# A change to a kernel

A Trainium2 kernel in raw Bass for eight cores. Each change is traced through the code before it is run; then its result is given, and at the end why.

## The inputs

From the reference program:

~~~python
kernel_name = 'mk_vit_tower_cls_d2_tok_img512_r4_559c61'
~~~

The reference program's inputs, by name, type and shape, before any split over the cores:

~~~text
x: float32 [8, 32, 32, 29]
cls_tok: float32 [1, 1, 128]
L0_tok_W: float32 [29, 128]
L0_attn_Wq: float32 [128, 512]
L0_attn_Wk: float32 [128, 512]
L0_attn_Wv: float32 [128, 1024]
L0_attn_Wo: float32 [1024, 128]
L0_attn_bo: float32 [128]
L0_attn_gamma: float32 [128]
L0_attn_beta: float32 [128]
L0_ffn_W_q: float32 [128, 1024]
L0_ffn_keys: float32 [8, 64, 2, 64]
L0_ffn_down_embed: float32 [16384, 128]
L0_ffn_up_embed: float32 [16384, 128]
L1_attn_kernel: float32 [3, 128, 128]
L1_ffn_r_w1: float32 [128, 32]
L1_ffn_r_b1: float32 [32]
L1_ffn_r_w2: float32 [32, 3]
L1_ffn_r_b2: float32 [3]
L1_ffn_wq0: float32 [128, 128]
L1_ffn_wk0: float32 [128, 128]
L1_ffn_wv0: float32 [128, 128]
L1_ffn_wo0: float32 [128, 128]
L1_ffn_wq1: float32 [128, 128]
L1_ffn_wk1: float32 [128, 64]
L1_ffn_wv1: float32 [128, 64]
L1_ffn_wo1: float32 [128, 128]
L1_ffn_wq2: float32 [128, 128]
L1_ffn_wk2: float32 [128, 16]
L1_ffn_wv2: float32 [128, 16]
L1_ffn_wo2: float32 [128, 128]
~~~

## The kernel

This version passes the check below. Parts that the changes do not touch are left out, as marked.

~~~python
import math
from contextlib import ExitStack
import numpy as np
import concourse.bass as bass
from concourse import mybir
FP32 = mybir.dt.float32
I32 = mybir.dt.int32
FR = mybir.dt.float32r
ALU = mybir.AluOpType
ACT = mybir.ActivationFunctionType
AX = mybir.AxisListType.X
CORES = 8
IMAGES = 2
SEQ = 1025
F = 29
D = 128
H0, K0 = 8, 64
NE_HEADS, NKEYS, DKEY, TOPK = 8, 64, 64, 16
H1, K1 = 8, 16
KV_OPTS = (8, 4, 1)
RH = D // 4
T = 114
NT = 9
SP = T * NT
CH = 342
NC = SP // CH
LAST = SEQ - (NT - 1) * T
BANK = 512
RUN = [TOPK // (i + 1) for i in range(TOPK)]
START = [sum(RUN[:i]) for i in range(TOPK)]
NCAND = sum(RUN)
SINGLES = next(i for i in range(TOPK) if RUN[i] == 1)
REMOVED = -3.0e38
UNITS = H0 * NT
# ... lines 35 to 76 left out
def post_steps(slot, place):
    found = []
    for g in range(GROUPS - 1):
        k = 3 * (slot - post_slot(g)) + place
# ... lines 81 to 85 left out
def look_steps(slot):
    return [(lt, step) for lt in range(LOOKS_IN) for step in range(len(LOOK_AT)) if tile_slot(lt) + LOOK_AT[step] == slot]
def pool_steps(slot):
    return [(lt, step) for step in (3, 2, 0, 1) for lt in range(LOOKS_IN) if tile_slot(lt) + POOL_AT[step] == slot]
def look_exps(slot):
    return [lt for lt in range(LOOKS_IN) if slot == tile_slot(lt) + 9]
def lookahead_jobs():
    jobs = [(-1, 0, "k", 0, c) for c in range(NC)] + [(-1, 0, "q", 0, 0)] + [(-1, 0, "m", 0, c) for c in range(4)]
    for s in range(STREAM + LAST_SLOTS):
        if s % 3 == 0 and 0 <= s // 3 - 3 < ALL_CHUNKS:
            jobs.append((s, 0, "o", 0, s // 3 - 3))
        for p, slots in enumerate(OWN_KEYS):
            if s in slots[:NC]:
                jobs.append((s, 0, "k", p + 1, slots.index(s)))
# ... lines 100 to 103 left out
        if s % 6 in (2, 4, 5) and 0 <= (s - PEER_KEYS) // 6 < 4:
            jobs.append((s, 0, "k", 4 + (s - PEER_KEYS) // 6, (2, 4, 5).index(s % 6)))
# ... lines 106 to 110 left out
        if s in SETUP_SLOTS:
            jobs.append((s, 2, "w", 0, SETUP_SLOTS.index(s)))
# ... lines 113 to 117 left out
            if s == look_slot(g) + 1 and g < GROUPS_IN:
                jobs.append((s, 2, "d", 0, g))
        for kind, slots in (("e", OWN_WEIGHTS_T), ("u", OWN_EXPERTS), ("y", OWN_TOKENS)):
            if s in slots:
                jobs.append((s, 2, kind, 0, slots.index(s)))
        jobs += [(s, 2, "s", 0, 2 * lt + side) for lt in range(LOOKS_IN + 1) for side in range(2)
                 if s == tile_slot(lt) + 3 * side]
# ... lines 125 to 158 stand in the diff
    return job[2] in "kq"
def pairs_before(i):
    return sum(is_pair(job) for job in JOBS[:i])
def projections_before(i):
    return sum(job[2] in "kqv" for job in JOBS[:i])
def job_of(kind, n, c):
    return next(i for i in range(len(JOBS)) if JOBS[i][2:] == (kind, n, c))
def moves_of(i):
    return 4 if JOBS[i][2] == "k" else 8
def moved_through(i):
    n = pairs_before(i)
    return 16 * sum(moves_of(k) for k in range(i + 1) if is_pair(JOBS[k]) and (n - pairs_before(k)) % STAGED == 0)
def job_bank(i):
    return i if i < FIRST_JOBS else 7
def vit_kernel(nc, x, cls_tok, W, Wq, Wk, Wv, Wo, bo, gamma, beta, W_q, keys, down, up, qkv,
               r_w1, r_b1, r_w2, r_b2, wq, wk, wv, wo, pe, out):
    ctx = ExitStack()
    with ctx:
        def sb(name, shape, dt=FP32):
            return ctx.enter_context(nc.sbuf_tensor(name, shape, dt))
        def signal(name):
            return ctx.enter_context(nc.semaphore(name))
        ps = ctx.enter_context(nc.psum_tensor("ps", [128, 8 * BANK], FP32))
        def banks(first, n, p, w):
            return ps[0:p, first * BANK:(first + n) * BANK].rearrange("p (n w) -> p n w", n=n)[:, :, 0:w]
        ident = sb("ident", [128, 128])
        sum_row = sb("sum_row", [128, 128])
        marks = sb("marks", [128, 3, 2, K1])
# ... lines 187 to 216 left out
        chosen = sb("chosen", [128, 3 * D + 2 * H1 * 4 * K1])
        w_sel = chosen[:, 0:3 * D]
        w_thrice = chosen[:, 3 * D:].rearrange("p (n h r c) -> p n h r c", n=2, h=H1, r=4)
        xnT_look = chosen[:, 0:SP]
        look_qT = chosen[:, 0:NE_HEADS * 2 * DKEY]
        wo_sel = sb("wo_sel", [128, 2, D])
# ... lines 223 to 226 left out
        xnT = sb("xnT", [D, SP])
# ... lines 228 to 247 left out
        stage = sb("stage", [128, 2048])
# ... lines 249 to 273 left out
        o2T = big[:, o:o + 2 * SP].rearrange("p (g s) -> p g s", g=2)
        o += 2 * SP
        p2 = big[0:T, o:o + 8 * CH].rearrange("p (r j q) -> p r j q", r=4, j=2)
        o = max(o + 8 * CH, 2 * SP + NT * D + 4 * SP)
        q4, o = place("q4", o, [128, 4, SP], FR)
        head_rows = (slice(0, 64), slice(64, T))
        k4, o = place("k4", o, [128, 4, SP], FR)
# ... lines 281 to 284 left out
        v2, o = place("v2", o, [T, NT, H1, 32])
        top = sb("top", [T, 2, 2, NE_HEADS, TOPK])
        sims = sb("sims", [T, 2, NE_HEADS * NKEYS])
        cand = stage[0:T, 0:2 * NE_HEADS * NCAND].rearrange("p (r h c) -> p r h c", r=2, h=NE_HEADS)
        left = stage[0:T, 2 * NE_HEADS * NCAND:4 * NE_HEADS * NCAND].rearrange("p (r h c) -> p r h c", r=2, h=NE_HEADS)
# ... lines 290 to 294 left out
        wexpT = stage[0:NCAND, 0:SP]
        value_sb = stage[0:T, 4 * NE_HEADS * NCAND:4 * NE_HEADS * NCAND + 3 * D].rearrange("p (j d) -> p j d", j=3)
# ... lines 297 to 374 left out
        mean_ready = signal("mean_ready")
        r1_ps = signal("r1_ps")
        r1_ready = signal("r1_ready")
        r2_ps = signal("r2_ps")
        route_in = signal("route_in")
        route_exp = signal("route_exp")
# ... lines 381 to 388 stand in the diff
        build_read = signal("build_read")
# ... lines 390 to 395 stand in the diff
        xsum_ready = signal("xsum_ready")
        ksum_ps = signal("ksum_ps")
        s3_ps = signal("s3_ps")
        p3_ready = signal("p3_ready")
        pv3_quad = signal("pv3_quad")
        pads_zero = signal("pads_zero")
        o3_sb = signal("o3_sb")
# ... lines 403 to 413 left out
        def _(sp):
# ... lines 415 to 417 left out
            def load_image(b):
# ... lines 419 to 422 left out
                sp.dma_start(xin[0:LAST, NT - 1, :], xb[T * (NT - 1) - 1:SEQ - 1, :]).then_inc(x_loaded, 16)
# ... lines 424 to 440 left out
            load_late(stage[0:NKEYS, 0:1024].rearrange("k (h c) -> k h c", h=NE_HEADS),
                 keys.rearrange("h k s d -> k h (s d)"))
            for dst, src in ((stage[:, 1024:1152], down), (w_up, up)):
# ... lines 444 to 458 left out
            def move_keys(i, pair, c):
                if pair >= 4:
                    sp.wait_ge(score_ps, 2 * PHASE + 6 * (pair - 4) + 6)
                for j, rows in enumerate((low, high)):
                    to = (2 * pair % H0 + j, slice(CH * c, CH * (c + 1)))
                    move(i, k_all[low, to[0], to[1]], pair_high, rows)
                    move(i, k_all[high, to[0], to[1]], pair_rest, rows)
            def move_queries(i, pair):
                if pair >= 2:
                    sp.wait_ge(score_ps, 6 * (pair - 1))
                for j, rows in enumerate((low, high)):
                    for half in (low, high):
                        move(i, q_high[half, 2 * (pair % 2) + j, :], pair_high, rows)
                        move(i, q_rest[half, 2 * (pair % 2) + j, :], pair_rest, rows)
            for i, (_, _, kind, pair, c) in enumerate(JOBS):
# ... lines 474 to 479 left out
            def load_routes():
                sp.wait_ge(routes_free, 1)
                for i, nkv in enumerate(KV_OPTS):
                    sp.dma_start(w_all[:, i, 0:D], wq[i]).then_inc(routes_loaded, 16)
                    for hh in range(H1):
                        kv = hh * nkv // H1
                        for first, w in ((D, wk), (2 * D, wv)):
                            sp.dma_start(w_all[:, i, first + K1 * hh:first + K1 * (hh + 1)],
                                         w[i][:, kv * K1:(kv + 1) * K1]).then_inc(routes_loaded, 16)
                        sp.dma_start(wo_all[32 * (hh % 4):32 * (hh % 4) + K1, i, hh // 4, :],
                                     wo[i][hh * K1:(hh + 1) * K1, :]).then_inc(routes_loaded, 16)
            def finish():
                for c in range(NC):
                    first, end = 3 * c, min(3 * c + 3, NT - 1)
                    sp.wait_ge(ring_read, through_ring("out", c, 0))
                    sp.dma_start(out[T * first:T * end, :].rearrange("(t p) d -> p t d", p=T),
                                 y[:, first:end, :]).then_inc(stored, 16)
                sp.dma_start(out[T * (NT - 1):SEQ, :], y[0:LAST, NT - 1, :]).then_inc(stored, 16)
# ... lines 498 to 500 left out
        ROUTE_LOADS = 16 * len(KV_OPTS) * (1 + 3 * H1)
        @block.gpsimd
        def _(pool):
# ... lines 504 to 508 left out
            nc.gpsimd.memset(mring[:, :, SEQ:SP], 0.0).then_inc(pool_setup, 1)
# ... lines 510 to 512 left out
            nc.gpsimd.affine_select(out=sum_row[:].rearrange("p (j c) -> p j c", c=32),
                                    in_=sum_row[:].rearrange("p (j c) -> p j c", c=32),
                                    compare_op=ALU.not_equal, fill=1.0, base=-K1,
                                    pattern=[[-32, 4], [0, 32]], channel_multiplier=1)
            for n, (first, width) in enumerate(((2 * K1, K1), (K1, K1), (3 * K1, 2))):
                nc.gpsimd.affine_select(out=marks[:, n, :, 0:width], in_=marks[:, n, :, 0:width],
# ... lines 519 to 558 left out
            def add_values(cc):
                image, c, _ = block_of(cc)
# ... lines 561 to 576 left out
            def lookup_after():
                for t in range(LOOKS_IN, TILES + 2):
# ... lines 579 to 586 left out
                    if t == LOOKS_IN + 3:
                        link(nc.gpsimd.memset(v2[:], 0.0))
                        nc.gpsimd.memset(v2[:, :, :, K1:K1 + 1], 1.0).then_inc(pads_zero, 1)
            stream()
            pool.wait_ge(pv_done, ALL_CHUNKS)
            nc.gpsimd.memset(p1ring[:, :, SEQ:SP], 0.0).then_inc(p1_pads, 1)
# ... lines 593 to 601 left out
        def _(act):
            def copy(dst, src):
                return nc.scalar.activation(dst, src, ACT.Copy)
            def normed_T(k, dst, first):
                act.wait_ge(xnT_ps[k], 1)
                copy(dst[:].rearrange("p (c w) -> p c w", c=NC), banks(first, 3, D, CH)).then_inc(xnT_ready[k], 1)
            def summed_T(k, n):
# ... lines 609 to 614 left out
                copy(xnT[:, SEQ:SP], ps[:, (NC - 1) * BANK + SEQ - last_:(NC - 1) * BANK + CH]).then_inc(xnT_ready[k], 1)
            def patches(n):
                act.wait_ge(xT_ps, n)
                copy(xinT.rearrange("p (c w) -> p c w", c=NC), banks(0, 3, F, CH)).then_inc(xT_ready, 1)
            def sims_out(n):
# ... lines 620 to 622 left out
                copy(sims[:, n % 2, :], ps[0:T, 7 * BANK:8 * BANK]).then_inc(sim_sb, 1)
# ... lines 624 to 631 left out
            def look_tokens(g):
                act.wait_ge(tokens_ps, NC + g + 1)
                c = g % NC
                copy(xnT_look[:, CH * c:CH * (c + 1)], ps[:, 7 * BANK:7 * BANK + CH]).then_inc(tokens_sb, 1)
# ... lines 636 to 638 left out
            def weights_T(n):
                act.wait_ge(wexpT_ps, n)
                copy(wexpT.rearrange("p (c w) -> p c w", c=NC), banks(3, 3, NCAND, CH)).then_inc(wexpT_sb, 1)
            def stream():
                def values_out(cc):
                    at = 3 * cc % UNITS
# ... lines 645 to 652 left out
                def high_part(i):
                    _, _, kind, n, c = JOBS[i]
# ... lines 655 to 658 left out
                    if kind == "m":
                        act.wait_ge(fuse_ps, c + 1)
                        dst = (w_vT[:], w_vo[:])[c // 2][:, 4 * (c % 2):4 * (c % 2) + 4, :]
                        bank = ps[:, job_bank(i) * BANK:(job_bank(i) + 1) * BANK]
                        copy(dst.rearrange("p h n -> p (h n)"), bank).then_inc(fuse_sb, 1)
# ... lines 664 to 666 left out
                    if kind == "t":
                        act.wait_ge(tokens_ps, c + 1)
                        copy(xnT_peer[:, CH * c:CH * (c + 1)], ps[:, 7 * BANK:7 * BANK + CH]).then_inc(tokens_sb, 1)
# ... lines 670 to 674 left out
                    if kind == "e":
                        act.wait_ge(own_wexpT_ps, c + 1)
                        copy(xnT[0:NCAND, CH * c:CH * (c + 1)],
# ... lines 678 to 681 left out
                    if kind == "y":
                        act.wait_ge(xnT_ps[2], c + 1)
                        copy(xnT[:, CH * c:CH * (c + 1)], ps[:, 7 * BANK:7 * BANK + CH]).then_inc(xnT_ready[2], 1)
                        return
                    if kind == "w":
# ... lines 687 to 690 left out
                        copy(dst, ps[:, 7 * BANK:7 * BANK + dst.shape[1]]).then_inc(setup_sb, 1)
                        return
                    act.wait_ge(job_ps, projections_before(i) + 1)
                    bank = ps[:, job_bank(i) * BANK:(job_bank(i) + 1) * BANK]
                    if kind == "v":
                        if n >= H0:
                            act.wait_ge(pv_done, 2 * H0 + n - H0 + 1)
                        copy(v_all[:, n % H0, 3 * c:3 * c + 3, :].rearrange("p t d -> p (t d)"),
                             bank[0:T, 0:3 * D]).then_inc(high_done, 1)
                    else:
                        staged = pairs_before(i)
                        if staged >= STAGED:
                            earlier = next(k for k in range(i) if is_pair(JOBS[k]) and pairs_before(k) == staged - STAGED)
                            act.wait_ge(moved[staged % STAGED], moved_through(earlier))
                        copy(pair_high[:, staged % STAGED, :], bank[:, 0:CH]).then_inc(high_done, 1)
                for i in jobs_at(-1, 0):
                    high_part(i)
                for s in range(STREAM + LAST_SLOTS):
                    if s < STREAM:
# ... lines 710 to 712 left out
                        copy(ring[:, s % 2, :].rearrange("p (c w) -> p c w", c=NC),
                             banks(0, 3, T, CH)).then_inc(score_sb, 1)
# ... lines 715 to 717 left out
                    if 0 <= u < STREAM:
                        act.wait_ge(masked, u + 1)
                        nc.scalar.activation(mring[:, u % 3, 0:SEQ], mring[:, u % 3, 0:SEQ], ACT.Exp,
# ... lines 721 to 723 left out
                    if (s - 8) % 3 == 0 and 0 <= c < ALL_CHUNKS:
# ... lines 725 to 727 left out
                        copy(oT[:, c % 2, :], ps[:, 6 * BANK:6 * BANK + CH]).then_inc(oT_ready, 1)
# ... lines 729 to 731 left out
                    if 0 <= u < STREAM:
# ... lines 733 to 737 left out
                        copy(dst[:, :, :, T * j:T * (j + 1)],
                             banks(3, 3, T, CH).rearrange("p i (k q) -> p i k q", k=3)).then_inc(probT_sb, 1)
# ... lines 740 to 745 left out
            def second_projections():
                act.wait_ge(q1_ps, 1)
                nc.scalar.activation(q1T.rearrange("p (c w) -> p c w", c=NC), banks(0, 3, D, CH),
                                     ACT.Copy, scale=0.125).then_inc(q1_act, 1)
                act.wait_ge(q1_ps, 2)
                copy(k1T.rearrange("p (c w) -> p c w", c=NC), banks(3, 3, D, CH)).then_inc(k1_ready, 1)
                act.wait_ge(q1_ps, 3)
                copy(v1.rearrange("p (c j) d -> p c (j d)", c=NC), banks(0, 3, T, 3 * D)).then_inc(q1_act, 1)
            def look_and_attend():
                left = TILES - LOOKS_IN
                for s in range(NT + 1):
                    u = s - 1
                    if 0 <= u:
# ... lines 759 to 761 left out
                        copy(pt1[:, u % 2, :, :].rearrange("p (i k) q -> p i (k q)", i=NC),
                             banks(3, 3, T, CH)).then_inc(p1T_sb, 1)
                    if s < NT:
# ... lines 765 to 767 left out
                        nc.scalar.activation(p1ring[:, s % 2, 0:SEQ], ps[0:T, 0:SEQ], ACT.Exp,
# ... lines 769 to 780 left out
            def routed_setup():
# ... lines 782 to 785 left out
                for i, (kind, g, c) in enumerate(BUILDS):
# ... lines 787 to 789 left out
                    dst = qk_high[:, "qk".index(kind), CH * c:CH * (c + 1)]
                    src = ps[:, i % BUILD_BANKS * BANK:i % BUILD_BANKS * BANK + CH]
                    if kind == "q":
                        copy(dst, src).then_inc(build_high, 1)
                    else:
                        nc.scalar.activation(dst, src, ACT.Identity, bias=mark[:, 2:3],
                                             scale=1.0).then_inc(build_high, 1)
# ... lines 797 to 803 stand in the diff
                        kk = LAST if m % NT == NT - 1 else T
                        for n in (2 * m, 2 * m + 1):
# ... lines 806 to 812 stand in the diff
            def load(dst, src):
                NLOAD[0] += 16
                act.dma_start(dst, src).then_inc(loaded, 16)
            load(w_vo[:], Wv.rearrange("m (h d) -> m h d", h=H0))
            load(bo_t[:], bass.AP(bo.tensor, 0, [[0, T], [1, D]]))
            load(w_o0[:], Wo.rearrange("(h d) n -> d h n", h=H0))
            patches(1)
            patches(2)
            normed_T(0, xnT, 3)
# ... lines 822 to 827 left out
            copy(w_qT, ps[:, 7 * BANK:7 * BANK + D]).then_inc(q1_act, 1)
# ... lines 829 to 833 left out
        def _(dve):
            dve.wait_ge(pool_setup, 2)
            nc.vector.tensor_copy(rank[:], rank_i[:])
            nc.vector.reduce_max(mark[:], marks[:].rearrange("p n j c -> p n (j c)"),
                                 axis=AX).then_inc(dve_setup, 1)
# ... lines 839 to 887 left out
            def row_max(first, dst):
                return nc.vector.tensor_reduce(dst, ps[0:T, first:first + SEQ], axis=AX, op=ALU.max, negate=True)
            def beside_stream(s):
# ... lines 891 to 895 left out
                elif 0 <= s - RSTD_SLOT < RSTD_STEPS:
                    link(rstd_step(s - RSTD_SLOT, LN_EPS))
                elif 0 <= s - NORM_SLOT < NT:
# ... lines 899 to 902 left out
                elif s == TOKENS_SLOT + 5:
# ... lines 904 to 922 left out
            def own_step(s, place):
                if s == OWN_WEIGHTS and place == 0:
                    expert_weights(1)
                elif s in OWN_ADDS and place == 0:
                    c = OWN_ADDS.index(s)
# ... lines 928 to 931 left out
                elif s - 1 in OWN_ADDS and place == 1:
                    c = OWN_ADDS.index(s - 1)
# ... lines 934 to 984 left out
            def stream():
# ... lines 986 to 995 left out
                for s in range(STREAM + LAST_SLOTS):
                    early = s // 3 - 2
                    if s % 3 == 0 and SCALED <= early < ALL_CHUNKS:
                        at = 3 * early % UNITS
                        dve.wait_ge(prob_ready, 3 * early + 3)
                        nc.vector.reciprocal(rrec[:, at:at + 3], rowsum[:, at:at + 3]).then_inc(over_sums_ready, 1)
# ... lines 1002 to 1011 left out
                    if s % 3 == 0 and 0 <= cc < SCALED:
                        at = 3 * cc % UNITS
# ... lines 1014 to 1053 left out
            def best_of_tile(t):
                after = [0, 0]
                for half in range(3):
                    for side in range(2):
# ... lines 1058 to 1062 left out
                        else:
                            dve.wait_ge(dve_seq, after[side])
# ... lines 1065 to 1096 left out
            def over_heads(n):
                dve.wait_ge(wnorm_ready, n + 1)
                nc.vector.reduce_sum(wexp[:, n // NT, n % NT, :], prob_of(n).rearrange("p h c -> p c h"),
                                     axis=AX).then_inc(heads_added, 1)
# ... lines 1101 to 1163 left out
            def add_attended():
# ... lines 1165 to 1175 left out
                link(nc.vector.tensor_scalar(rs[0:LAST, NT - 1:NT], ps[0:LAST, 7 * BANK + NT - 1:7 * BANK + NT],
                                             -1.0, None, ALU.mult))
                nc.vector.reduce_max(small[0:T, 2:3], rs, axis=AX).then_inc(rs_part, 1)
                dve.wait_ge(rs_all, 1)
                link(nc.vector.scalar_tensor_tensor(eq, rs, small[0:T, 4:5], rank[:], ALU.is_equal, ALU.mult))
                nc.vector.reduce_max(small[0:T, 3:4], eq, axis=AX).then_inc(rs_part, 1)
# ... lines 1182 to 1188 left out
            def routed_setup():
                dve.wait_ge(xnT_ready[4], 2)
                nc.vector.tensor_scalar(small[:, 9:10], token_sums[:, 1, 0:1], token_sums[:, 1, 1:2], 1.0 / SEQ,
# ... lines 1192 to 1198 left out
                link(nc.vector.reduce_max(small[0:1, 12:13], lg, axis=AX))
# ... lines 1200 to 1203 left out
                link(nc.vector.reduce_max(small[0:1, 12:13], lg, axis=AX))
# ... lines 1205 to 1219 left out
                choose(w_sel, [w_all[:, i, :] for i in range(3)])
                for n, scale in enumerate((1.0 / math.sqrt(K1), 1.0)):
                    src = w_sel[:, D * n:D * (n + 1)].rearrange("p (h a c) -> p h a c", h=H1, a=1)
                    last = nc.vector.tensor_scalar(w_thrice[:, n, :, 0:3, :], src.broadcast_to([D, H1, 3, K1]),
                                                   scale, None, ALU.mult)
                last.then_inc(wsel_ready, 1)
                for i, (kind, g, c) in enumerate(BUILDS):
                    dve.wait_ge(build_high, i + 1)
                    part = slice(CH * c, CH * (c + 1))
                    sign = q_sign if kind == "q" else k_sign
                    nc.vector.scalar_tensor_tensor(
# ... lines 1231 to 1250 stand in the diff
                p, c = stage // NC, stage % NC
                tiles = slice(6 * c, 6 * c + 6)
                def of(v):
                    return v[:].rearrange("p (g n) -> p g n", g=4)[:, 2 * p:2 * p + 2, tiles]
                thirds = third_max.rearrange("p (g n) c -> p g n c", g=4)[:, 2 * p:2 * p + 2, tiles, :]
                link(nc.vector.tensor_reduce(of(rowmax), thirds, axis=AX, op=ALU.min))
                link(nc.vector.tensor_copy(of(max_high), of(rowmax)))
                heads = mpad[:, 2 * p:2 * p + 2, 3 * c:3 * c + 3, :].rearrange("p g t (j m) -> p g (t j) m", j=2)
# ... lines 1259 to 1276 stand in the diff
                                            ALU.add).then_inc(ring_read, 1)
                elif kind == "sum":
                    over = small[0:T, 20:20 + 3 * 4]
                    nc.vector.reciprocal(over, bank[0:T, 0:3 * 4]).then_inc(ring_read, 1)
                    dve.wait_ge(ring_read, r + 1)
                    nc.vector.tensor_copy(over_sums.rearrange("p (n c) -> p n c", c=32),
                                          over.rearrange("p (n a) -> p n a", a=1).broadcast_to([T, 12, 32])
                                          ).then_inc(over_ready, 1)
                elif kind == "norm":
                    part = (slice(None), n // NC, slice(CH * (n % NC), CH * (n % NC + 1)))
                    nc.vector.tensor_tensor(o2T[part], o2T[part], bank[:, 0:CH], ALU.mult).then_inc(ring_read, 1)
                else:
                    tiles = (slice(None), slice(3 * n, 3 * n + 3), slice(None))
                    nc.vector.tensor_tensor(y[tiles].rearrange("p t d -> p (t d)"), bank[0:T, 0:3 * D],
                                            h[tiles].rearrange("p t d -> p (t d)"), ALU.add).then_inc(ring_read, 1)
            def first_tokens(dst, n):
                dve.wait_ge(tok_ready, n)
                nc.vector.tensor_tensor(wide(dst), banks(0, 3, T, 3 * D), wide(base), ALU.add).then_inc(tok_read, 1)
# ... lines 1295 to 1308 left out
            link(nc.vector.tensor_tensor(wide(h_new), banks(3, 3, T, 3 * D), wide(h_new), ALU.add))
# ... lines 1310 to 1317 left out
        def _(pe_):
            def mm(out_, lhsT, rhs, start=True, stop=True):
                return nc.tensor.matmul(out_, lhsT, rhs, start=start, stop=stop)
            def look_weights(c):
# ... lines 1322 to 1326 left out
                if c < 2:
                    for n in range(4):
                        at = (4 * c + n) * 128
                        last = nc.tensor.transpose(ps[:, first + n * 128:first + (n + 1) * 128],
                                                   look_q[:, at:at + 128], ident[:])
                elif c == 2:
                    for hh in range(NE_HEADS):
                        last = nc.tensor.transpose(ps[:, first + hh * NKEYS:first + (hh + 1) * NKEYS],
                                                   stage[0:NKEYS, hh * 128:(hh + 1) * 128], ident[0:NKEYS, 0:NKEYS])
                elif c == 3:
                    last = nc.tensor.transpose(ps[:, first:first + NCAND], stage[0:NCAND, 1024:1152],
                                               ident[0:NCAND, 0:NCAND])
                else:
                    rows = slice(DKEY * (c - 4), DKEY * (c - 3))
                    for hh in range(NE_HEADS):
                        last = mm(ps[:, first + hh * NKEYS:first + (hh + 1) * NKEYS],
                                  look_qT[rows, hh * 128:(hh + 1) * 128], look_keysT[rows, hh * NKEYS:(hh + 1) * NKEYS])
                last.then_inc(setup_ps, 1)
            def three_chunks(first, lhsT, rhs):
                for c in range(NC):
                    last = mm(ps[0:lhsT.shape[1], (first + c) * BANK:(first + c) * BANK + CH], lhsT,
                              rhs[:, CH * c:CH * (c + 1)])
                return last
            def tokens_T(src, width, first=0):
                for t in range(NT):
                    at = (first + t // 3) * BANK + (t % 3) * T
                    last = nc.tensor.transpose(ps[0:width, at:at + T], src[:, t, :], ident[0:T, 0:T])
                return last
            def by_token(first, xT_, rhs):
                for t in range(NT):
                    at = (first + t // 3) * BANK + (t % 3) * D
                    last = mm(ps[0:T, at:at + D], xT_[:, T * t:T * (t + 1)], rhs)
# ... lines 1359 to 1370 left out
            def similarities(n):
                t, side = n // 2 % NT, n % 2
                mm(ps[0:T, 7 * BANK:8 * BANK], xnT_look[:, T * t:T * (t + 1)],
# ... lines 1374 to 1379 left out
            def fuse_weights(i, c):
# ... lines 1381 to 1383 left out
                for n in range(4):
# ... lines 1385 to 1388 left out
                    else:
                        last = mm(dst, w_vT[:, hh, :], w_o0[:, hh, :])
                last.then_inc(fuse_ps, 1)
            def stream():
                def wait_bank(i):
# ... lines 1394 to 1397 left out
                    elif kind == "o":
# ... lines 1399 to 1421 left out
                def own_job(kind, c):
# ... lines 1423 to 1430 left out
                    elif kind == "u":
                        pe_.wait_ge(own_wexpT_sb, c + 1)
                        for t in tiles:
                            last = mm(ps[0:T, first + D * (t % 3):first + D * (t % 3 + 1)],
                                      xnT[0:NCAND, T * t:T * (t + 1)], w_up[:])
# ... lines 1436 to 1442 left out
                def job(i):
                    _, _, kind, n, c = JOBS[i]
                    if i >= FIRST_JOBS:
                        wait_bank(i)
                    if kind == "o":
                        pe_.wait_ge(oT_ready, c + 1)
                        for j in range(3):
                            at = 7 * BANK + j * D
                            last = nc.tensor.transpose(ps[0:T, at:at + D], oT[:, c % 2, T * j:T * (j + 1)], ident[:])
# ... lines 1452 to 1473 left out
                    bank = ps[:, job_bank(i) * BANK:(job_bank(i) + 1) * BANK]
                    if kind == "v":
                        if (n, c) == (0, 0):
                            pe_.wait_ge(fuse_sb, 4)
                        src = xnT_peer if n >= H0 else xnT
                        for j in range(3):
                            t = 3 * c + j
                            last = mm(bank[0:T, j * D:(j + 1) * D], src[:, T * t:T * (t + 1)], w_vo[:, n % H0, :])
                    elif kind == "k":
                        p = n % 4
                        src = xnT_peer if n >= 4 else xnT
                        last = mm(bank[:, 0:CH], w_k0[:, 2 * K0 * p:2 * K0 * (p + 1)], src[:, CH * c:CH * (c + 1)])
                    else:
                        image, c, head = block_of(2 * n)
                        src = xnT_peer if image else xnT
                        last = mm(bank[:, 0:CH], w_q0[:, K0 * head:K0 * (head + 2)], src[:, CH * c:CH * (c + 1)])
# ... lines 1490 to 1494 left out
                for s in range(STREAM + LAST_SLOTS):
                    if s < STREAM:
# ... lines 1497 to 1505 left out
                        for n, q_part in enumerate((q_high, q_rest)):
                            for c in range(NC):
                                last = mm(ps[0:T, c * BANK:c * BANK + CH],
# ... lines 1509 to 1514 left out
                    if 0 <= cc < ALL_CHUNKS:
# ... lines 1516 to 1523 left out
                        for kt in range(3 * j, 3 * j + 3):
                            last = mm(ps[:, 6 * BANK:6 * BANK + CH], v_all[:, head, kt, :],
                                      pt_whole[:, cc % 2, CH * kt:CH * (kt + 1)],
                                      start=(kt == 0), stop=(kt == NT - 1))
# ... lines 1528 to 1532 left out
                    if 0 <= u < STREAM:
# ... lines 1534 to 1536 left out
                        for kt in range(NT):
                            at = (3 + kt // 3) * BANK + (kt % 3) * T
                            last = nc.tensor.transpose(ps[0:T, at:at + T], mring[:, u % 3, T * kt:T * (kt + 1)],
                                                       ident[0:T, 0:T])
                        last.then_inc(probT_ps, 1)
                    for i in jobs_at(s, 2):
                        job(i)
            def values(m):
                gc, kt = m // NT, m % NT
# ... lines 1546 to 1556 stand in the diff
            def look_hidden(g):
                for j in range(3):
                    t = 3 * (g % NC) + j
                    at = 7 * BANK + j * NCAND
                    last = mm(ps[0:T, at:at + NCAND], xnT_look[:, T * t:T * (t + 1)], w_down[:])
                last.then_inc(hexp_ps, 1)
            def look_tokens(g):
# ... lines 1564 to 1571 left out
            def second_projections():
                pe_.wait_ge(xnT_ready[2], NC)
                three_chunks(0, w_a1[:, 0, :], xnT).then_inc(q1_ps, 1)
                three_chunks(3, w_a1[:, 1, :], xnT).then_inc(q1_ps, 1)
                pe_.wait_ge(q1_act, 1)
                by_token(0, xnT, w_a1[:, 2, :]).then_inc(q1_ps, 1)
                pe_.wait_ge(q1_act, 2)
            def look_and_attend():
                left = TILES - LOOKS_IN
                pe_.wait_ge(k1_ready, 1)
                for s in range(NT + 2):
                    if s < NT:
                        if s >= 1:
                            pe_.wait_ge(p1_ready, s)
                        for c0, c1 in ((0, 512), (512, 1024), (1024, SEQ)):
                            last = mm(ps[0:T, c0:c1], q1T[:, T * s:T * (s + 1)], k1T[:, c0:c1])
                        last.then_inc(s1_ps, 1)
                    u = s - 1
                    if 0 <= u < NT:
# ... lines 1591 to 1595 left out
                        for kt in range(NT):
                            at = (3 + kt // 3) * BANK + (kt % 3) * T
                            last = nc.tensor.transpose(ps[0:T, at:at + T], p1ring[:, u % 2, T * kt:T * (kt + 1)],
# ... lines 1599 to 1601 left out
                    if 0 <= u < NT:
# ... lines 1603 to 1605 left out
                        for kt in range(NT):
                            last = mm(ps[0:T, 6 * BANK:6 * BANK + D], pt1[:, u % 2, kt, :], v1[:, kt, :],
                                      start=(kt == 0), stop=(kt == NT - 1))
# ... lines 1609 to 1626 left out
            def row_sums():
# ... lines 1628 to 1631 left out
                mm(ps[:, 6 * BANK:6 * BANK + 1], w_a1[:, 1, :], small[:, 8:9]).then_inc(ksum_ps, 1)
                pe_.wait_ge(ksum_ready, 1)
                pe_.wait_ge(q1_act, 3)
                mm(ps[:, 6 * BANK:6 * BANK + 1], w_qT, small[:, 6:7]).then_inc(ksum_ps, 1)
                pe_.wait_ge(ksum_ready, 2)
                for t in range(NT):
                    last = mm(ps[0:T, 7 * BANK + t:7 * BANK + t + 1], xnT[:, T * t:T * (t + 1)], small[:, 7:8])
                last.then_inc(rs_ps, 1)
            def routed_setup():
                normed_T(4, 0)
                pe_.wait_ge(mean_ready, 1)
                mm(ps[0:RH, 6 * BANK:6 * BANK + 1], rw1[:], small[:, 9:10]).then_inc(r1_ps, 1)
                pe_.wait_ge(r1_ready, 1)
                mm(ps[0:1, 7 * BANK:7 * BANK + 3], small[0:RH, 10:11], rw2[:]).then_inc(r2_ps, 1)
                pe_.wait_ge(onehot, 1)
                mm(ps[:, 6 * BANK:6 * BANK + 3], ones1[:], small[0:1, 50:53]).then_inc(onehot_ps, 1)
                pe_.wait_ge(wsel_ready, 1)
                for i, (kind, g, c) in enumerate(BUILDS):
                    if i >= BUILD_BANKS:
                        pe_.wait_ge(build_read, i - BUILD_BANKS + 1)
                    w = w_thrice[:, "qk".index(kind), 2 * g:2 * g + 2, :, :].rearrange("p h r c -> p (h r c)")
                    mm(ps[:, i % BUILD_BANKS * BANK:i % BUILD_BANKS * BANK + CH], w,
# ... lines 1654 to 1678 stand in the diff
                        last = nc.tensor.transpose(bank[:, T * i:T * (i + 1)], mpad[:, n, 3 * c + i, :], ident[0:T, 0:T])
                elif kind == "sum":
                    pe_.wait_ge(o3_sb, n + 1)
                    heads = sum_row[:].rearrange("p (j c) -> p j c", c=32)[:, :, 0]
                    for i in range(3):
                        t = 3 * (n % NC) + i
                        last = mm(bank[0:T, 4 * i:4 * i + 4], o2T[:, n // NC, T * t:T * (t + 1)], heads)
                elif kind == "norm":
                    pe_.wait_ge(over_ready, n + 1)
                    for i in range(3):
                        last = nc.tensor.transpose(bank[:, T * i:T * (i + 1)], stage[0:T, 128 * i:128 * (i + 1)],
                                                   ident[0:T, 0:T])
                else:
                    pe_.wait_ge(ring_read, through_ring("norm", NC + n, 0))
                    for i in range(3):
                        t = 3 * n + i
                        for g in range(2):
                            last = mm(bank[0:T, D * i:D * (i + 1)], o2T[:, g, T * t:T * (t + 1)], wo_sel[:, g, :],
# ... lines 1697 to 1725 stand in the diff
            patches(2)
            normed_T(0, 3)
            pe_.wait_ge(tok_read, 2)
            pe_.wait_ge(loaded, NLOAD[0])
            stream()
            second_projections()
            look_and_attend()
# ... lines 1733 to 1741 left out
def position_table():
    position = np.arange(2 * (SEQ - 1), dtype=np.float32)[:, None]
    div_term = np.exp(np.arange(0, D, 2, dtype=np.float32) * (-math.log(10000.0) / D))
    pe = np.zeros((2 * (SEQ - 1), D), dtype=np.float32)
# ... lines 1746 to 1748 left out
    table[1:SEQ] = pe[:SEQ - 1]
    return table
def kernel(**inputs):
# ... lines 1752 to 1760 left out
    out = nc.dram_tensor("out", (SEQ, D), FP32, kind="ExternalOutput").ap()
    a = [aps[n] for n in _INS]
    last = a[19:]
# ... lines 1764 to 1769 left out
~~~

## The check

Each version is built for the chip and then run in the instruction-level simulator with its race detector on. The run must end, and the outputs must be finite and agree with the reference within bounds. A version can fail by a data race, a semaphore race, a deadlock, NaN or inf, wrong values, a read of memory that it has not written, or a refusal by the build. The simulator fills memory that was never written with NaN and refuses most reads of bytes that still belong to an earlier tile.

## Change 1, to the kernel above

~~~diff
--- before.py
+++ after.py
@@ -125,34 +125,45 @@
     return jobs
 JOBS = lookahead_jobs()
 FIRST_JOBS = sum(job[0] < 0 for job in JOBS)
-def ring_items():
-    def maxima(stage):
-        p, c = stage // NC, stage % NC
-        units = [(g * NT + t) * 2 + j for g in (2 * p, 2 * p + 1) for t in range(3 * c, 3 * c + 3) for j in range(2)]
-        return [("max", n, part) for n in units for part in range(NC)]
-    items = [(-1,) + item for item in maxima(0)]
-    for stage in range(STAGES2):
-        after = maxima(stage + 1) if stage + 1 < STAGES2 else []
-        slot = max(NT * stage - 2, -1)
-        items += [(slot,) + item for item in after[:AHEAD]]
-        items += [(slot, "shift", g, stage % NC) for g in (2 * (stage // NC), 2 * (stage // NC) + 1)]
-        later = after[AHEAD:]
-        items += [(NT * stage + k * (NT - 2) // len(later),) + item for k, item in enumerate(later)]
-    items += [(min(NT * (n + 1) + 2, QUADS + 1), "sum", n, 0) for n in range(STAGES2)]
-    items += [(min(NT * (n + 1) + 3, QUADS + 1), "norm", n, 0) for n in range(STAGES2)]
-    items += [(min(NT * (NC + c + 1) + 4, QUADS + 1), "out", c, 0) for c in range(NC)]
-    return sorted(items, key=lambda item: item[0])
+def maxima(stage):
+    p, c = stage // NC, stage % NC
+    return [("max", g * NT + t, part) for g in (2 * p, 2 * p + 1) for t in range(3 * c, 3 * c + 3) for part in range(NC)]
+def shift(stage, n):
+    return [("shift", 2 * (stage // NC) + n, stage % NC)] if stage < STAGES2 else []
+def slot_items(m):
+    stages = [maxima(stage) for stage in range(STAGES2)] + [[], []]
+    items = []
+    if m < 0:
+        for k, item in enumerate(stages[0]):
+            items += [item] + ([("v", k // 6, 0)] if k % 6 == 5 else [])
+        ahead = stages[1][:AHEAD]
+        return items + ahead[:2] + shift(0, 0) + ahead[2:3] + shift(0, 1) + ahead[3:]
+    stage, r = m // NT, m % NT
+    if m < QUADS:
+        own = stages[stage + 1][AHEAD + 2 * r:AHEAD + 2 * r + 2] if r < 7 else stages[stage + 2][2 * r - 14:2 * r - 12]
+        items += [("score", 2 * m, 0)] + own[:1] + [("score", 2 * m + 1, 0)]
+        items += (shift(stage + 1, 1) if r == 8 else []) + own[1:]
+    if 1 <= m <= QUADS:
+        items += [("values", m - 1, 0)]
+    items += shift(stage + 1, 0) if r == 7 else []
+    items += [("sum", n, 0) for n in range(STAGES2) if m == min(NT * (n + 1) + 2, QUADS + 1)]
+    items += [("norm", n, 0) for n in range(STAGES2) if m == min(NT * (n + 1) + 3, QUADS + 1)]
+    return items + [("out", c, 0) for c in range(NC) if m == min(NT * (NC + c + 1) + 4, QUADS + 1)]
 AHEAD = 4
 STAGES2 = 2 * NC
 PASS1 = 4 * NT * 2
 QUADS = 2 * NC * NT
-RING = ring_items()
+PLAN = [item for m in range(-1, QUADS + 2) for item in slot_items(m)]
+PAIRED = [item for item in PLAN if item[0] in ("max", "score")]
+RING = [item for item in PLAN if item[0] not in ("max", "score", "values")]
 BUILDS = [(kind, g, c) for g in range(4) for kind in "qk" for c in range(NC)]
 BUILD_BANKS = 5
 def through_ring(*item):
-    return 1 + next(r for r in range(len(RING)) if RING[r][1:] == item)
-def items_at(slot):
-    return [r for r, item in enumerate(RING) if item[0] == slot]
+    return 1 + RING.index(item)
+def paired_before(k, kind):
+    return sum(item[0] == kind for item in PAIRED[:k])
+def pair_banks(*item):
+    return 2 * (PAIRED.index(item) % 3)
 def jobs_at(slot, place):
     return [i for i, job in enumerate(JOBS) if job[:2] == (slot, place)]
 def is_pair(job):
@@ -381,8 +392,6 @@
         onehot = signal("onehot")
         onehot_ps = signal("onehot_ps")
         wsel_ready = signal("wsel_ready")
-        v2_ps = signal("v2_ps")
-        v2_ready = signal("v2_ready")
         build_ps = signal("build_ps")
         over_ready = signal("over_ready")
         build_high = signal("build_high")
@@ -390,6 +399,8 @@
         m_ready = signal("m_ready")
         ring_ps = signal("ring_ps")
         ring_read = signal("ring_read")
+        max_ps = signal("max_ps")
+        max_read = signal("max_read")
         routes_free = signal("routes_free")
         routes_loaded = signal("routes_loaded")
         thrice_zero = signal("thrice_zero")
@@ -797,7 +808,7 @@
             def result_chunk(gc):
                 g, c = gc // NC, gc % NC
                 act.wait_ge(pv3_quad, (gc + 1) * NT)
-                copy(o2T[:, g, CH * c:CH * (c + 1)], ps[:, 4 * BANK:4 * BANK + CH]).then_inc(o3_sb, 1)
+                copy(o2T[:, g, CH * c:CH * (c + 1)], ps[:, 6 * BANK:6 * BANK + CH]).then_inc(o3_sb, 1)
             def routed_attention():
                 for m in range(QUADS + 1):
                     if m < QUADS:
@@ -806,7 +817,7 @@
                             act.wait_ge(s3_ps, n + 1)
                             if n >= 4:
                                 act.wait_ge(pv3_quad, n // 2 - 1)
-                            nc.scalar.activation(p2[0:kk, n % 4, :, :], banks(2 * (n % 2), 2, kk, CH),
+                            nc.scalar.activation(p2[0:kk, n % 4, :, :], banks(pair_banks("score", n, 0), 2, kk, CH),
                                                  ACT.Exp).then_inc(p3_ready, 1)
                     if m > 0 and m % NT == 0:
                         result_chunk(m // NT - 1)
@@ -1231,20 +1242,14 @@
                         (q4 if kind == "q" else k4)[0:T, g, part], qk_high[0:T, "qk".index(kind), part].bitcast(FP32),
                         sign[0:T, :], ps[0:T, i % BUILD_BANKS * BANK:i % BUILD_BANKS * BANK + CH],
                         ALU.mult, ALU.add).then_inc(build_read, 1)
-                for r, item in enumerate(RING):
-                    ring_step(r, *item[1:])
-                    if item[1:] == ("shift", 0, 0):
-                        routed_values()
+                for item in PLAN:
+                    if item[0] == "max":
+                        pair_max(*item[1:])
+                    elif item in RING:
+                        ring_step(*item)
+                    if item == ("shift", 3, NC - 1):
                         choose(wo_sel[:].rearrange("p g n -> p (g n)"),
                                [wo_all[:, i, :, :].rearrange("p g n -> p (g n)") for i in range(3)])
-            def routed_values():
-                dve.wait_ge(pads_zero, 1)
-                dve.wait_ge(v2_ps, NC)
-                for c in range(NC):
-                    last = nc.vector.tensor_copy(
-                        v2[:, 3 * c:3 * c + 3, :, 0:K1],
-                        ps[0:T, c * BANK:c * BANK + 3 * D].rearrange("p (t h c) -> p t h c", t=3, h=H1))
-                last.then_inc(v2_ready, 1)
             over_sums = stage[0:T, 0:3 * 128]
             third_max = stage[0:T, SP + CH:SP + CH + NC * PASS1].rearrange("p (n c) -> p n c", c=NC)
             def stage_max(stage):
@@ -1259,18 +1264,26 @@
                 nc.vector.tensor_copy(heads[:, :, :, 3 * K1], of(max_high).bitcast(FP32))
                 nc.vector.tensor_tensor(heads[:, :, :, 3 * K1 + 1], of(rowmax), of(max_high).bitcast(FP32),
                                         ALU.subtract).then_inc(m_ready, 1)
-            def ring_step(r, kind, n, c):
+            def pair_max(u, part):
+                k = paired_before(PAIRED.index(("max", u, part)), "max")
+                width = min(CH, SEQ - CH * part)
+                dve.wait_ge(max_ps, k + 1)
+                nc.vector.tensor_reduce(third_max[:, 2 * u:2 * u + 2, part],
+                                        banks(pair_banks("max", u, part), 2, T, width), axis=AX, op=ALU.max,
+                                        negate=True).then_inc(max_read, 1)
+                g, t = u // NT, u % NT
+                if (g % 2, t % 3, part) == (1, 2, NC - 1):
+                    dve.wait_ge(max_read, k + 1)
+                    stage_max(g // 2 * NC + t // 3)
+            def ring_step(kind, n, c):
+                r = RING.index((kind, n, c))
                 dve.wait_ge(ring_ps, r + 1)
-                bank = ps[:, (5 + r % 3) * BANK:(6 + r % 3) * BANK]
-                if kind == "max":
-                    width = min(CH, SEQ - CH * c)
-                    last = nc.vector.tensor_reduce(third_max[:, n, c:c + 1], bank[0:T, 0:width], axis=AX, op=ALU.max,
-                                                   negate=True)
-                    last.then_inc(ring_read, 1)
-                    g, t, j = n // (2 * NT), n // 2 % NT, n % 2
-                    if (g % 2, t % 3, j, c) == (1, 2, 1, NC - 1):
-                        dve.wait_ge(ring_read, r + 1)
-                        stage_max(g // 2 * NC + t // 3)
+                bank = ps[:, 7 * BANK:8 * BANK]
+                if kind == "v":
+                    dve.wait_ge(pads_zero, 1)
+                    nc.vector.tensor_copy(v2[:, 3 * n:3 * n + 3, :, 0:K1],
+                                          bank[0:T, 0:3 * D].rearrange("p (t h c) -> p t h c", t=3, h=H1)
+                                          ).then_inc(ring_read, 1)
                 elif kind == "shift":
                     part = slice(CH * c, CH * (c + 1))
                     nc.vector.tensor_tensor(q4[0:T, n, part], bank[0:T, 0:CH], q4[0:T, n, part].bitcast(FP32),
@@ -1546,11 +1559,11 @@
                 kk = LAST if kt == NT - 1 else T
                 pe_.wait_ge(p3_ready, 2 * m + 2)
                 if m == 0:
-                    pe_.wait_ge(v2_ready, 1)
+                    pe_.wait_ge(ring_read, through_ring("v", NC - 1, 0))
                 if kt == 0 and gc >= 1:
                     pe_.wait_ge(o3_sb, gc)
                 for j in range(4):
-                    last = mm(ps[32 * j:32 * j + 32, 4 * BANK:4 * BANK + CH],
+                    last = mm(ps[32 * j:32 * j + 32, 6 * BANK:6 * BANK + CH],
                               v2[0:kk, kt, 4 * (gc // NC) + j, :], p2[0:kk, 2 * (m % 2) + j // 2, j % 2, :],
                               start=(kt == 0), stop=(kt == NT - 1))
                 last.then_inc(pv3_quad, 1)
@@ -1654,25 +1667,37 @@
                        xnT[:, CH * c:CH * (c + 1)]).then_inc(build_ps, 1)
                 pe_.wait_ge(build_read, len(BUILDS))
                 pe_.wait_ge(pads_zero, 1)
-                for r in items_at(-1):
-                    ring_item(r)
-                    if r % 6 == 5 and r // 6 < NC:
-                        for t in range(r // 6 * 3, r // 6 * 3 + 3):
-                            at = t // 3 * BANK + t % 3 * D
-                            last = mm(ps[0:T, at:at + D], xnT[:, T * t:T * (t + 1)], w_sel[:, 2 * D:3 * D])
-                        last.then_inc(v2_ps, 1)
-            def in_thirds(items, split):
-                a, b = (len(items) // 3, 2 * len(items) // 3) if split else (0, 0)
-                return items[:a], items[a:b], items[b:]
-            def ring_item(r):
-                _, kind, n, c = RING[r]
-                if r >= 3:
-                    pe_.wait_ge(ring_read, r - 2)
-                bank = ps[:, (5 + r % 3) * BANK:(6 + r % 3) * BANK]
-                if kind == "max":
-                    g, t, j = n // (2 * NT), n // 2 % NT, n % 2
-                    rows = head_rows[j]
-                    last = mm(bank[0:T, 0:CH], q4[rows, g, T * t:T * (t + 1)], k4[rows, g, CH * c:CH * (c + 1)])
+            def pair_free(k):
+                if k >= 3 and PAIRED[k - 3][0] == "max":
+                    pe_.wait_ge(max_read, paired_before(k - 2, "max"))
+                elif k >= 3:
+                    pe_.wait_ge(p3_ready, paired_before(k - 2, "score"))
+            def pair_max(u, part):
+                pair_free(PAIRED.index(("max", u, part)))
+                g, t, first = u // NT, u % NT, pair_banks("max", u, part)
+                for j, rows in enumerate(head_rows):
+                    at = (first + j) * BANK
+                    last = mm(ps[0:T, at:at + CH], q4[rows, g, T * t:T * (t + 1)], k4[rows, g, CH * part:CH * (part + 1)])
+                last.then_inc(max_ps, 1)
+            def pair_scores(n):
+                gc, kt = n // 2 // NT, n // 2 % NT
+                g, c, first = 2 * (gc // NC) + n % 2, gc % NC, pair_banks("score", n, 0)
+                kk = LAST if kt == NT - 1 else T
+                pair_free(PAIRED.index(("score", n, 0)))
+                pe_.wait_ge(ring_read, through_ring("shift", g, c))
+                for j, rows in enumerate(head_rows):
+                    at = (first + j) * BANK
+                    last = mm(ps[0:kk, at:at + CH], k4[rows, g, T * kt:T * kt + kk], q4[rows, g, CH * c:CH * (c + 1)])
+                last.then_inc(s3_ps, 1)
+            def ring_item(kind, n, c):
+                r = RING.index((kind, n, c))
+                if r >= 1:
+                    pe_.wait_ge(ring_read, r)
+                bank = ps[:, 7 * BANK:8 * BANK]
+                if kind == "v":
+                    for i in range(3):
+                        t = 3 * n + i
+                        last = mm(bank[0:T, D * i:D * (i + 1)], xnT[:, T * t:T * (t + 1)], w_sel[:, 2 * D:3 * D])
                 elif kind == "shift":
                     pe_.wait_ge(m_ready, n // 2 * NC + c + 1)
                     for i in range(3):
@@ -1697,29 +1722,15 @@
                                       start=(g == 0), stop=(g == 1))
                 last.then_inc(ring_ps, 1)
             def routed_attention():
-                for m in range(QUADS + 2):
-                    thirds = in_thirds(items_at(m), m < QUADS)
-                    if m < QUADS:
-                        gc, kt = m // NT, m % NT
-                        c = gc % NC
-                        pe_.wait_ge(ring_read, through_ring("shift", 2 * (gc // NC) + 1, c))
-                        kk = LAST if kt == NT - 1 else T
-                        for n in (2 * m, 2 * m + 1):
-                            if n >= 2:
-                                pe_.wait_ge(p3_ready, n - 1)
-                            for j in range(2):
-                                g = 2 * (gc // NC) + n % 2
-                                at = (2 * (n % 2) + j) * BANK
-                                rows = head_rows[j]
-                                last = mm(ps[0:kk, at:at + CH], k4[rows, g, T * kt:T * kt + kk],
-                                          q4[rows, g, CH * c:CH * (c + 1)])
-                            last.then_inc(s3_ps, 1)
-                            for r in thirds[n - 2 * m]:
-                                ring_item(r)
-                    if 1 <= m <= QUADS:
-                        values(m - 1)
-                    for r in thirds[2]:
-                        ring_item(r)
+                for item in PLAN:
+                    if item[0] == "max":
+                        pair_max(*item[1:])
+                    elif item[0] == "score":
+                        pair_scores(item[1])
+                    elif item[0] == "values":
+                        values(item[1])
+                    else:
+                        ring_item(*item)
             pe_.wait_ge(pool_setup, 2)
             patches(1)
             pe_.wait_ge(tok_read, 1)
~~~

### Trace

1. Hunks in order, without judgement.
 - The schedule is rebuilt. `ring_items` becomes `slot_items`, `PLAN`, `PAIRED` and `RING`. Score and max work rotates over three bank pairs (0-1, 2-3, 4-5), and every other ring item uses bank 7.
 - Signals `v2_ps` and `v2_ready` go; `max_ps` and `max_read` come.
 - ACT: `result_chunk` reads bank 6, and exp reads `pair_banks("score", n, 0)`.
 - DVE: the loop walks `PLAN`. `routed_values` becomes ring kind "v". `choose(wo_sel...)` moves from after `("shift", 0, 0)` to after `("shift", 3, NC - 1)`. `pair_max` reduces two banks at once.
 - PE: `values` accumulates in bank 6. `pair_free`, `pair_max`, `pair_scores` and a one-bank `ring_item` are new, and `routed_attention` walks `PLAN`.

2. Is every maximum in `PLAN` exactly once? `maxima(stage)` has 2·3·3 = 18 items.
 - Slot -1 emits stage 0's 18 and stage 1's first 4.
 - For r = 0..6, `stages[stage + 1][4 + 2r : 6 + 2r]` gives items 4..17. For r = 7 and 8, `stages[stage + 2]` gives items 0..3.
 - Stages 6 and 7 are the two empty lists, and the largest index used is 5+2 = 7. The count is complete.

3. Pair banks. Item k uses pair k % 3, and `pair_free` waits for the reader of item k-3.
 - If that item is a max, the count is `paired_before(k - 2, "max")`, which includes item k-3. DVE increments `max_read` once per max, in queue order.
 - If it is a score, `p3_ready` is used and ACT increments it in the same score order.
 - k = 3 waits for `max_read >= 1`. In the last stage only scores remain, so score 2m waits for exp 2m-3.
 - The first three pairs reach banks 0-5 after `pe_.wait_ge(build_read, len(BUILDS))`, which covers build banks 0-4. Bank 5 already took the first ring item of the old code at this same point. The j = 0 and j = 1 row tiles write different banks. No collision follows.

4. Can the exp wait close a cycle? Exp n waits for `pv3_quad >= n//2 - 1`.
 - Exp 4 needs `values(0)`, which PE issues in slot 1, before score 4.
 - At m = 9 PE issues scores 18 and 19, then `values(8)`, which needs `p3_ready >= 18`. ACT then runs `result_chunk(0)`, which needs `pv3_quad >= 9`.
 - `values(9)` in slot 10 waits for `o3_sb >= 1`, and the copy before it reads bank 6. In slot 54 `values(53)` feeds result chunk 5, and sum 5 in slot 55 waits for `o3_sb >= 6`. These close without a cycle.

5. Reduction shapes. The input is [114, 2, width] with width 342, 342, 341. The output `third_max[:, 2 * u:2 * u + 2, part]` is [114, 2]. The old index `(g * NT + t) * 2 + j` equals 2u + j, so `stage_max` finds the same cells. `dve.wait_ge(max_read, k + 1)` precedes its read. VectorE takes one PSUM tensor input here, which is legal.

6. Ring in one bank. PE waits for `ring_read >= r` before item r, and DVE follows the same order in `PLAN`. "v" items 0..2 fall after maxima 5, 11 and 17. `values(0)` waits for `through_ring("v", NC - 1, 0)`, which replaces `v2_ready`. The wait on `pads_zero` stays on both engines. Shift (0,0) needs `m_ready >= 1`, and DVE produces it after max 17. Scores 0 and 1 wait for shifts (0,0) and (1,0). Writing `q4` on DVE follows its `max_ps` waits, so the matmul reads of that part are done.

7. The moved `choose(wo_sel...)`. Which slot holds `("shift", 3, NC - 1)`? `shift(stage, n)` gives g = 2·(stage//3) + n and c = stage % 3, so g = 3, c = 2 means stage 5, n = 1. It is emitted by `shift(stage + 1, 1) if r == 8` with stage 4, that is m = 4·9 + 8 = 44.

8. Who reads `wo_sel`? The "out" item on PE does: `o2T[:, g, T * t:T * (t + 1)], wo_sel[:, g, :]`. Its slots are min(9·(3 + c + 1) + 4, 55): out 0 at 40, out 1 at 49, out 2 at 55. Out 0 therefore comes before the DVE choice at slot 44.

9. Could a wait hold out 0 until the choice? Out 0 waits for the previous ring item and for `through_ring("norm", NC + 0, 0)`. Norm 3 is at slot min(9·4 + 3, 55) = 39. Neither follows shift (3,2). In the old code the choice stood after shift (0,0), ahead of all norm increments on DVE, so that same wait covered it. Now it does not.

10. Is this a race? DVE reaches the choice only after `ring_step("out", 0, 0)`, which waits for `ring_ps` from out 0's last matmul. The read is thus strictly before the write, on every schedule. It is a deterministic early read, neither unordered nor a deadlock.

11. What bytes does out 0 read? `wo_sel = sb("wo_sel", [128, 2, D])` is its own allocation. The only writer printed is `choose`. Whether lines 223 to 226 lay another view over it is left out. With the printed lines the bytes are unwritten, filled with NaN. The matmul sums over all 128 rows, so bank 7's three tiles become NaN. DVE adds `h` and stores `y[:, 0:3, :]`, which `finish` sends to `out`.

12. Other effects of the late choice. `wo_all`'s location and the columns `choose` reads are left out, so overlap with `p2`, `o2T` or `small[0:T, 20:32]` cannot be decided here. Out 1 and out 2 come after slot 44 and are ordered by their norm waits.

13. Weighing. Bank rotation, counts and ordering close. The certain fault is out 0 in slot 40 reading `wo_sel` before slot 44 fills it. NaN in the first 342 output rows is the likely first symptom. A report as an unwritten read is the near alternative, and finite wrong values would need an unseen earlier alias of `wo_sel`.

Verdict before the run: it produces NaN or inf (chance of passing: 4 in 100).

### Result

The version read memory that it had not written, or went out of bounds.

~~~text
RuntimeError: Attempt to read data for sbuf tensor wo_sel (id: 34) accessed memory that's uninitialized
~~~

## Trying a fix

Steps 8 to 11 already found this fault: the refused read of `wo_sel` is that of `("out", 0, 0)` in slot 40, while `choose` writes it after `("shift", 3, NC - 1)` in slot 44. The choice must precede norm 3 on DVE, the increment that out 0 awaits. After `("shift", 0, 0)` it also keeps its former order before the exponentials.

~~~diff
--- before.py
+++ after.py
@@ -1248,5 +1248,5 @@
                     elif item in RING:
                         ring_step(*item)
-                    if item == ("shift", 3, NC - 1):
+                    if item == ("shift", 0, 0):
                         choose(wo_sel[:].rearrange("p g n -> p (g n)"),
                                [wo_all[:, i, :, :].rearrange("p g n -> p (g n)") for i in range(3)])
~~~

The choice now stands on DVE before shift (1,0) and all norm increments, so each out item's wait covers the write of `wo_sel`, and scores 0 and 1 still wait for a later DVE step. No count or allocation changes. The risk is a second fault that the unwritten read hid, in the last stages, the outputs or the bank rotation; the trace's counts close, so a pass is likely. Chance of passing: 88 in 100.

The patched version passed the check.

The run confirms that the choice after `("shift", 0, 0)` comes early enough and that no further fault shows in this check; the patched version was not run on a chip. The patch cures the order and adds no wait. Two statements made before the run are wrong about score 0. In the changed `pair_scores`, the only shift that score 0 waits for is (0,0), whose increment stands before the choice, and no other wait of the PE program up to score 0 lies behind the choice. Score 0 and exponential 0 may therefore run beside `choose`, whereas the old code made every score wait for shift (1,0) or a later shift. Only from score 1 on is the choice ordered before them. The location of `wo_all` is in omitted lines, so that no buffer is shared there rests on the run, which reported no race. It gives up only the later place of the choice. Any item of Vector's program after `("shift", 0, 0)` and before norm 3 would also precede out 0's read.

## Why change 1 failed

The rule is that a buffer is written before its first read; the message enforces it and the code shows it broken. Before the change the choice preceded every norm increment in Vector's program, so out 0's norm wait stood behind it. A chip would multiply by whatever bytes lay in `wo_sel`, giving wrong first output rows.

The trace in hindsight. The cause was found, but the predicted symptom was not the reported one. Steps 7 to 10 decided it, and their slots recount correctly.

Step 13 is false: "NaN in the first 342 output rows is the likely first symptom". The simulator stopped at the read of `wo_sel`, which that step ranked only as "the near alternative".

Step 11 left open an aliasing view in omitted lines; the message shows that at least some bytes read were unwritten. Step 12's doubt about `wo_all` is not settled for slot 44; the patched version passed with the choice after `("shift", 0, 0)`, in slot -1. The trace named no second fault.

To carry over. When a schedule rewrite moves a one-time fill to another item, compute the slot of the fill and of its earliest reader, and check that the reader's wait is incremented after the fill. If the reader is a matmul that always runs first and nothing else wrote its bytes in SBUF, expect the unwritten read itself to be reported before any NaN.
